# Choice of PSUM banks for the attention score matmuls, and the waits that guard them

A Trainium2 kernel in raw Bass, reviewed for correctness before it was run.

## The reference

~~~python
import numpy as np
import jax
import jax.numpy as jnp
def _softmax(x, axis=-1):
    return jax.nn.softmax(x, axis=axis)
def _gelu(x):
    return jax.nn.gelu(x, approximate=True)
def _silu(x):
    return jax.nn.silu(x)
def _sigmoid(x):
    return jax.nn.sigmoid(x)
def _layernorm(x, axis=-1, eps=1e-05):
    m = jnp.mean(x, axis=axis, keepdims=True)
    v = jnp.var(x, axis=axis, keepdims=True)
    return (x - m) / jnp.sqrt(v + eps)
def _scatter_add(tgt, idx, src, axis=0):
    return tgt.at[idx].add(src)
def _segment_sum(src, seg, n):
    return jax.ops.segment_sum(src, seg, n)
kernel_name = 'mk_xattn_ffn_d1_seqx_r4_ec5ece'
def setup_inputs(seed: int=0):
    np.random.seed(seed)
    _w = jnp.asarray
    def _rec_inputs():
        import jax
        import jax.numpy as jnp
        _rk = jax.random.key(seed)
        x = -0.0002928 + 1 * jax.random.normal(jax.random.fold_in(_rk, 1), (8, 512, 256), jnp.float32)
        _lenS = 512 - jax.random.randint(jax.random.fold_in(_rk, 7), (8,), 0, max(1, 512 // 4) + 1, jnp.int32)
        _lenS2 = 1601 - jax.random.randint(jax.random.fold_in(_rk, 8), (8,), 0, max(1, 1601 // 4) + 1, jnp.int32)
        _ctx_1024P = jax.random.normal(jax.random.fold_in(_rk, 11), (8, 16, 256), jnp.float32)
        _ctx_1024c = jax.random.dirichlet(jax.random.fold_in(_rk, 511), 0.3 * jnp.ones((16,), jnp.float32), (8, 1601))
        _ctx_1024t = jnp.einsum('bsk,bkd->bsd', _ctx_1024c, _ctx_1024P)
        _ctx_1024t = _ctx_1024t * jax.lax.rsqrt(jnp.mean(jnp.square(_ctx_1024t)) + 1e-12) * 0.953939
        ctx_1024 = -1.39393e-06 + 0.999914 * (_ctx_1024t + 0.3 * jax.random.normal(jax.random.fold_in(_rk, 611), (8, 1601, 256), jnp.float32))
        return (x, ctx_1024)
    x, ctx_1024 = _rec_inputs()
    def _L0_xattn_setup():
        import jax, jax.numpy as jnp
        import numpy as np
        EMBED = 256
        HEADS = 16
        HEAD_DIM = EMBED // HEADS
        B, S = (2, 512)
        def _split_heads(x):
            b, s, _ = x.shape
            return x.reshape(b, s, HEADS, HEAD_DIM).transpose(0, 2, 1, 3)
        key = jax.random.key(seed)
        ks = jax.random.split(key, 11)
        sc = 1.0 / np.sqrt(EMBED)
        d = {'query': jax.random.normal(ks[0], (B, S, EMBED), jnp.float32), 'key': jax.random.normal(ks[1], (B, S, EMBED), jnp.float32), 'value': jax.random.normal(ks[2], (B, S, EMBED), jnp.float32), 'Wq': jax.random.normal(ks[3], (EMBED, EMBED), jnp.float32) * sc, 'bq': jnp.zeros((EMBED,), jnp.float32), 'Wk': jax.random.normal(ks[4], (EMBED, EMBED), jnp.float32) * sc, 'bk': jnp.zeros((EMBED,), jnp.float32), 'Wv': jax.random.normal(ks[5], (EMBED, EMBED), jnp.float32) * sc, 'bv': jnp.zeros((EMBED,), jnp.float32), 'Wo': jax.random.normal(ks[6], (EMBED, EMBED), jnp.float32) * sc, 'bo': jnp.zeros((EMBED,), jnp.float32)}
        return d
    _L0_xattn_all = _L0_xattn_setup()
    _L0_xattn_in = {k: v for k, v in _L0_xattn_all.items() if k in ('Wq', 'bq', 'Wk', 'bk', 'Wv', 'bv', 'Wo', 'bo')}
    del _L0_xattn_all
    def _L0_ffn_setup():
        import jax, jax.numpy as jnp
        import numpy as np
        BLOCK = 16
        _GRID = jnp.array([0.0, 0.5, 1.0, 1.5, 2.0, 3.0, 4.0, 6.0], dtype=jnp.float32)
        _MID = jnp.array([0.25, 0.75, 1.25, 1.75, 2.5, 3.5, 5.0], dtype=jnp.float32)
        def fp4_quant_dequant(x):
            shape = x.shape
            xb = x.reshape(shape[:-1] + (shape[-1] // BLOCK, BLOCK))
            scale = jnp.max(jnp.abs(xb), axis=-1, keepdims=True) / 6.0
            scale = jnp.maximum(scale, jnp.float32(1e-12))
            xn = xb / scale
            idx = jnp.searchsorted(_MID, jnp.abs(xn))
            q = _GRID[idx] * jnp.sign(xn) * scale
            return q.reshape(shape)
        def fp4_linear(x, w):
            xq = fp4_quant_dequant(x)
            wq = fp4_quant_dequant(w)
            return jnp.einsum('bsk,nk->bsn', xq, wq)
        key = jax.random.key(seed)
        k1, k2, k3, k4 = jax.random.split(key, 4)
        H, I = (256, 704)
        x = jax.random.normal(k1, (4, 1024, H), dtype=jnp.float32)
        w_gate = jax.random.normal(k2, (I, H), dtype=jnp.float32) * 0.02
        w_up = jax.random.normal(k3, (I, H), dtype=jnp.float32) * 0.02
        w_down = jax.random.normal(k4, (H, I), dtype=jnp.float32) * 0.02
        return {'x': x, 'w_gate': w_gate, 'w_up': w_up, 'w_down': w_down}
    _L0_ffn_all = _L0_ffn_setup()
    _L0_ffn_in = {k: v for k, v in _L0_ffn_all.items() if k in ('w_gate', 'w_up', 'w_down')}
    del _L0_ffn_all
    return {'x': x, 'ctx_1024': ctx_1024, 'L0_xattn_Wq': _L0_xattn_in['Wq'], 'L0_xattn_bq': _L0_xattn_in['bq'], 'L0_xattn_Wk': _L0_xattn_in['Wk'], 'L0_xattn_bk': _L0_xattn_in['bk'], 'L0_xattn_Wv': _L0_xattn_in['Wv'], 'L0_xattn_bv': _L0_xattn_in['bv'], 'L0_xattn_Wo': _L0_xattn_in['Wo'], 'L0_xattn_bo': _L0_xattn_in['bo'], 'L0_ffn_w_gate': _L0_ffn_in['w_gate'], 'L0_ffn_w_up': _L0_ffn_in['w_up'], 'L0_ffn_w_down': _L0_ffn_in['w_down']}
def reference(x, ctx_1024, L0_xattn_Wq, L0_xattn_bq, L0_xattn_Wk, L0_xattn_bk, L0_xattn_Wv, L0_xattn_bv, L0_xattn_Wo, L0_xattn_bo, L0_ffn_w_gate, L0_ffn_w_up, L0_ffn_w_down):
    import jax
    import jax.numpy as jnp
    def _L0_xattn_ref(query, key, value, Wq, bq, Wk, bk, Wv, bv, Wo, bo):
        import jax, jax.numpy as jnp
        import numpy as np
        EMBED = 256
        HEADS = 16
        HEAD_DIM = EMBED // HEADS
        B, S = (2, 512)
        def _split_heads(x):
            b, s, _ = x.shape
            return x.reshape(b, s, HEADS, HEAD_DIM).transpose(0, 2, 1, 3)
        q = _split_heads(query @ Wq.T + bq)
        k = _split_heads(key @ Wk.T + bk)
        v = _split_heads(value @ Wv.T + bv)
        scale = 1.0 / np.sqrt(HEAD_DIM).astype(np.float32)
        attn = jnp.einsum('bhqd,bhkd->bhqk', q, k) * scale
        attn = jax.nn.softmax(attn, axis=-1)
        out = jnp.einsum('bhqk,bhkd->bhqd', attn, v)
        out = out.transpose(0, 2, 1, 3).reshape(query.shape[0], -1, EMBED)
        return out @ Wo.T + bo
    def _L0_ffn_ref(x, w_gate, w_up, w_down):
        import jax, jax.numpy as jnp
        import numpy as np
        BLOCK = 16
        _GRID = jnp.array([0.0, 0.5, 1.0, 1.5, 2.0, 3.0, 4.0, 6.0], dtype=jnp.float32)
        _MID = jnp.array([0.25, 0.75, 1.25, 1.75, 2.5, 3.5, 5.0], dtype=jnp.float32)
        def fp4_quant_dequant(x):
            shape = x.shape
            xb = x.reshape(shape[:-1] + (shape[-1] // BLOCK, BLOCK))
            scale = jnp.max(jnp.abs(xb), axis=-1, keepdims=True) / 6.0
            scale = jnp.maximum(scale, jnp.float32(1e-12))
            xn = xb / scale
            idx = jnp.searchsorted(_MID, jnp.abs(xn))
            q = _GRID[idx] * jnp.sign(xn) * scale
            return q.reshape(shape)
        def fp4_linear(x, w):
            xq = fp4_quant_dequant(x)
            wq = fp4_quant_dequant(w)
            return jnp.einsum('bsk,nk->bsn', xq, wq)
        gate = fp4_linear(x, w_gate)
        y = fp4_linear(x, w_up)
        h = jax.nn.silu(gate) * y
        return fp4_linear(h, w_down)
    x = x + _L0_xattn_ref(_layernorm(x, axis=-1), ctx_1024, ctx_1024, L0_xattn_Wq, L0_xattn_bq, L0_xattn_Wk, L0_xattn_bk, L0_xattn_Wv, L0_xattn_bv, L0_xattn_Wo, L0_xattn_bo)
    x = x + _L0_ffn_ref(_layernorm(x, axis=-1), L0_ffn_w_gate, L0_ffn_w_up, L0_ffn_w_down)
    return x
_drawn_inputs = setup_inputs
def setup_inputs(seed=0):
    import zlib
    import numpy as np
    out = dict(_drawn_inputs(seed))
    spreads = {'L0_xattn_bq': (0.0, 0.407),
     'L0_xattn_bk': (0.0, 0.8),
     'L0_xattn_bv': (0.0, 0.1),
     'L0_xattn_bo': (0.0, 0.1)}
    factors = {}
    for name, (base, spread) in spreads.items():
        noise = np.random.default_rng([zlib.crc32(name.encode()), seed]).standard_normal(out[name].shape)
        drawn = base * np.exp(spread * noise) if base else spread * noise
        out[name] = jnp.asarray(drawn.astype(out[name].dtype))
    for name, factor in factors.items():
        out[name] = (out[name] * factor).astype(out[name].dtype)
    return out
~~~

## The kernel before

This version passed the check below.

Parts that the change does not touch are left out, as marked.

~~~python
import concourse.bass as bass
from concourse import mybir
from contextlib import ExitStack
F32 = mybir.dt.float32
BF16 = mybir.dt.bfloat16
I32 = mybir.dt.int32
ALU = mybir.AluOpType
ACT = mybir.ActivationFunctionType
AX = mybir.AxisListType
B, S, E, T, H, D = 8, 512, 256, 1601, 16, 16
I = 704
NC2 = E // 128
QT = S // 128
NKT = 13
KROWS = [128] * (T // 128) + [T % 128]
KOFF = [sum(KROWS[:i]) for i in range(NKT)]
CW = [401, 400, 400, 400]
COFF = [0, 401, 801, 1201]
TP = 1602
HG = 4
NG = H // HG
STEPS = NG * NKT
NB = 16
NF = (I + 127) // 128
FW = [128] * (I // 128) + ([I % 128] if I % 128 else [])
IH = I // 2
WP = 88
WT = I // WP
WPIECES = 6
SCALE = float(D) ** -0.5
TINY = 1e-12
ROUND = 1.5 * 2.0 ** 22
EXPONENT = 0x7F800000
LN_EPS = 1e-5
K_PARTS = [[0, 0, 1], [0, 1, 2]]
Q_PARTS = [[0, 1, 0], [2, 1, 0]]
HALF = 64
LEAD = 3 * D
MAXROW = LEAD
ROWS = HALF + LEAD
BLOCKS = 6 * 16
BANK = 512
FULL = T // BANK
REST = T - FULL * BANK
PIECES = [0, 2, 6, 10, NKT - 1]
M_HEADS = QT * FULL + 1
M_GROUP = 2 * M_HEADS
M_BATCH = NG * M_GROUP
M_LEAD = 18
CATCH_UP = 2 * M_LEAD - M_GROUP
WIDE = 35
SHIFT = {"next": 2, "early": 1, "att": 0, "late": -1}
PARTS = {"pre": ("early", "next"), "first": ("att", "early", "once", "next"), "loop": ("att", "early", "late"), "last": ("att", "late"), "tail": ("late",)}
SLOTS = {
# ... lines 55 to 107 left out
PRE_SLOTS = {
# ... lines 109 to 116 left out
TAIL_SLOTS = {
# ... lines 118 to 128 left out
}
def slots(kind, n):
    return {"pre": PRE_SLOTS, "tail": TAIL_SLOTS}.get(kind, SLOTS).get(n, ([], []))
PER = {}
# ... lines 133 to 136 left out
PAIRS = (NKT + 1) // 2
PER["ctx2"] = PAIRS
DVE_EXTRA = {
# ... lines 140 to 148 left out
PRE_EXTRA = {
# ... lines 150 to 153 left out
TAIL_EXTRA = {
# ... lines 155 to 160 left out
EXTRAS = {"pre": PRE_EXTRA, "first": DVE_EXTRA, "loop": DVE_EXTRA, "last": DVE_EXTRA, "tail": TAIL_EXTRA}
W_SCALE_AT = {17: 0, 19: 1, 28: 2, 31: 3, 38: 4, 41: 5}
W_POWER_AT = {20: 0, 22: 1, 30: 2, 33: 3, 40: 4, 43: 5}
POOL_WORK = {
# ... lines 165 to 169 left out
PRE_POOL = {9: [("early", "q", 0)], 34: [("early", "q", 1)], **{35 + j: [("early", "k", 4 + j)] for j in range(4)}}
TAIL_POOL = {0: POOL_WORK[0], 6: [("late", "hscaled", 0)], 7: [("late", "hround", 0)], 8: [("late", "hround", 1)], 9: [("late", "hround", 2)]}
LINKS = {"early": 13, "late": 43}
class Iteration:
    def __init__(self, kind, i, ahead):
        self.kind, self.i, self.ahead, self.parts = kind, i, ahead, PARTS[kind]
        if kind == "loop" and self.batch("next") < B:
            self.parts = PARTS[kind] + ("next",)
    def batch(self, part):
        return self.i + (self.ahead + SHIFT[part])
    def count(self, part, per, k):
        return self.batch(part) * per + k
class SharedBanks:
    def __init__(self):
        self.seq = {k: [j for n in range(STEPS) for side in slots(k, n) for j in side if j[2] in p] for k, p in PARTS.items()}
        self.width = {k: {"pre": 3, "tail": 7}.get(k, 1) for k in PARTS}
    def bank(self, kind, job):
        return self.seq[kind].index(job) % self.width[kind]
    def prior(self, kind, job):
        n, w = self.seq[kind].index(job), self.width[kind]
        return self.seq[kind][n - w] if n >= w else None
    def last(self, kind, bank):
        return [j for j in self.seq[kind] if self.bank(kind, j) == bank][-1]
BANKS = SharedBanks()
def xattn_ffn(nc, x, ctx_in, wqT, wkT, wvT, woT, bq, bk, bv, bo, w_gate, w_up, w_down, out, scr_k, scr_q):
    es = ExitStack()
    with es:
        def sb(name, shape, dt=F32):
            return es.enter_context(nc.sbuf_tensor(name, shape, dt))
        def ps(name, shape):
            return es.enter_context(nc.psum_tensor(name, shape, F32))
        def sem(name):
            return es.enter_context(nc.semaphore(name))
        ident = sb("ident", [128, 128])
        wq, wk, wv, wo = (sb(n, [128, NC2, E]) for n in ("wq", "wk", "wv", "wo"))
        one = sb("one", [128, 1])
        bqk, bvc = sb("bqk", [128, 2, NC2]), sb("bvc", [128, NC2])
        bob = sb("bob", [128, E])
        wguT = sb("wguT", [128, NC2, 2 * I])
        wdT = sb("wdT", [128, NF, E])
        cin = sb("cin", [128, NKT * E])
        ctx_rows = cin[:, :].rearrange("p (t n) -> p t n", t=NKT)
        kp = cin[:, 0:3 * TP // 2].bitcast(BF16).rearrange("p (a n) -> p a n", a=3)
        kx = [cin[:, 3 * TP // 2 + 402 * j:3 * TP // 2 + 402 * j + 401] for j in range(2)]
        ctxT = sb("ctxT", [128, NC2, TP])
        qp = sb("qp", [128, 3, S], BF16)
        qx = sb("qx", [128, S])
        kstack = sb("kstack", [ROWS, H, TP], BF16)
        qstack = sb("qstack", [ROWS, H, S], BF16)
        vv = sb("vv", [128, NKT, H // 2, 3 * D])
        vpart = vv[:, :, :, :].rearrange("p t a (b d) -> p t a b d", b=3)
        prob = sb("prob", [128, 2, HG, S])
        xn = sb("xn", [128, QT, E])
        x1 = sb("x1", [128, QT, E])
# ... lines 224 to 239 left out
        ah, sh, rh = (sb(n, [128, QT, I // NB]) for n in ("ah", "sh", "rh"))
        cmx = sb("cmx", [128, 2, HG, QT * (FULL + 1)])
        nmx = sb("nmx", [128, 2, HG * QT])
        nmf, nmr = sb("nmf", [HG * QT, 128]), sb("nmr", [HG * QT, 128])
        nmp = sb("nmp", [HG * QT, 2, 3, 128], BF16)
        tiny = sb("tiny", [128, QT * E // NB])
# ... lines 246 to 271 left out
        s_out = sem("s_out")
        def need(eng, s, value):
            if value > 0:
                eng.wait_ge(s, value)
        def iterations(eng, body):
            body(Iteration("pre", 0, -1))
            body(Iteration("first", 0, 0))
            for i in range(B - 2):
                body(Iteration("loop", i, 1))
            body(Iteration("last", 0, B - 1))
            body(Iteration("tail", 0, B))
        def jobs(it, n, side):
            return [j for j in slots(it.kind, n)[side] if j[2] in it.parts]
        def job_count(it, job):
            kind, j, part = job
            if kind == "ctx2":
# ... lines 288 to 295 left out
        def guest(it, job):
            if job[0] != "v" or it.kind == "pre":
                return None
            part = {"early": "next", "att": "early"}[job[2]]
            return ("ctxT", job[1], part) if part in it.parts else None
        def job_bank(it, job):
            if job[0] == "ctxT":
                return misc[:, 2 * 128:]
            b = BANKS.bank(it.kind, job)
            return misc[:, :] if b == 0 else st[:, b - 1, :] if b < 3 else mx[:, (b - 3) // 2, (b - 3) % 2, :]
        def maxima(it, n):
            part, first, number = ("early", 2 * (n - STEPS + M_LEAD), 2) if n >= STEPS - M_LEAD else ("att", 2 * (n + M_LEAD), 2)
            if it.kind == "first" and n < CATCH_UP:
                first, number = M_GROUP + 3 * n, 3
            if part not in it.parts or it.kind == "pre" and first >= M_GROUP:
                return []
            found = []
            for q in range(first, first + number):
                g, j = divmod(q, M_GROUP)
                pair, piece = divmod(j, M_HEADS)
                found.append((part, q, g, j, 2 * pair, piece))
            return found
        def score_bank(it, n, pair, h):
            return mx[:, 0, h, :] if it.kind == "last" and n >= WIDE and pair else st[:, h, :]
        def rows_rounding(it, k):
            return mt[:, 0:512] if it.kind == "tail" else ht[:, :, :].rearrange("p t n -> p (t n)")[:, 512 * k:512 * (k + 1)]
        def raw_piece(p):
            rows, n = (WP, 4 * E) if p < 4 else (128, I)
            return ht[0:rows, :, :].rearrange("p t n -> p (t n)")[:, 1024 * (p % 2):1024 * (p % 2) + n], rows, n
        def piece_rounding(p):
            _, rows, n = raw_piece(p)
            return mt[0:rows, 0:n] if p % 2 == 0 else rowsT[:, :, :].rearrange("p c n -> p (c n)")[0:rows, 0:n]
        def piece_scales(p):
            rows, n = (WP, 4 * E) if p < 4 else (128, I)
            return [a[0:rows, :, :].rearrange("p t n -> p (t n)")[:, 64 * (p % 2):64 * (p % 2) + n // NB] for a in (ah, sh, rh)]
        def blocks(ap):
            return ap.rearrange("p (a c) -> p a c", c=NB)
        def over(sc):
            return sc.unsqueeze(2).to_broadcast([sc.shape[0], sc.shape[1], NB])
        block = es.enter_context(nc.Block())
        @block.sync
        def _(sp):
            def x_in(it, part):
                need(sp, full["xnT"], it.count(part, 2, 0))
                if "late" in it.parts:
                    sp.wait_ge(free["gate"], it.count("late", 2 * QT, 2 * QT))
                sp.dma_start(xn[:, :, :], x[it.batch(part), :, :].rearrange("(t p) n -> p t n", p=128)).then_inc(s_x, 16)
            def ctx_in_rows(it, part):
                bi, n1 = it.batch(part), (NKT - 1) * 128
                for n in range(len(CW)):
                    need(sp, k_out[n], it.count(part, 32, 0))
                for piece, (t0, t1) in enumerate(zip(PIECES, PIECES[1:])):
                    sp.dma_start(ctx_rows[:, t0:t1, :], ctx_in[bi, t0 * 128:t1 * 128, :].rearrange("(t p) n -> p t n", p=128)).then_inc(s_ctx[piece], 16)
                sp.dma_start(ctx_rows[0:KROWS[-1], NKT - 1, :], ctx_in[bi, n1:T, :]).then_inc(s_ctx[-1], 16)
            def maxima_in(it, g, part):
                sp.wait_ge(nmp_ready, it.count(part, NG, g + 1))
                for a in range(3):
                    sp.dma_start(qstack[MAXROW + a:MAXROW + a + 1, HG * g:HG * (g + 1), :], nmp[:, g % 2, a, :]).then_inc(nm_row[g], 16)
            def queries_out(it, m):
                sp.wait_ge(q_split, it.count("early", 2, m + 1))
                for g in (2 * m, 2 * m + 1):
                    for blocks_in in q_stack[g]:
                        need(sp, blocks_in, it.count("early", BLOCKS, 0))
                sp.dma_start(scr_q[m * 128:(m + 1) * 128, :, :], qp[:, :, :]).then_inc(q_out, 16)
            def keys_out(it, m, pieces):
                for n in pieces:
                    w = CW[n]
                    if n == 0:
                        for g in (2 * m, 2 * m + 1):
                            for blocks_in in k_stack[g]:
                                need(sp, blocks_in, it.count("early", BLOCKS, 0))
                    sp.wait_ge(k_split[m], it.count("early", 4, n + 1))
                    sp.dma_start(scr_k[m * 128:(m + 1) * 128, :, COFF[n]:COFF[n] + w], kp[:, :, COFF[n]:COFF[n] + w]).then_inc(k_out[n], 16)
            def scores_read(it, g, part):
                need(sp, st_full, it.count("att", HG * STEPS, HG * NKT * (g + 1) if part == "early" else 0))
            def queries_in(it, g, part):
# ... lines 372 to 374 left out
                for rest in range(2):
                    for par in range(2):
                        for j, a in enumerate(Q_PARTS[rest]):
                            row = HALF * (par ^ rest) + D * j
                            sp.dma_start(qstack[row:row + D, HG * g + par:HG * (g + 1):2, :], src[:, HG * g + par:HG * (g + 1):2, a, :]).then_inc(q_stack[g][rest], 16)
            def keys_in(it, g, part):
                scores_read(it, g, part)
# ... lines 382 to 384 left out
                for rest in range(2):
                    for par in range(2):
                        for j, a in enumerate(K_PARTS[rest]):
                            row = HALF * (par ^ rest) + D * j
                            sp.dma_start(kstack[row:row + D, HG * g + par:HG * (g + 1):2, 0:T],
                                         src[:, HG * g + par:HG * (g + 1):2, a, :]).then_inc(k_stack[g][rest], 16)
            def values_in(it, g, part):
                sp.wait_ge(pvs_done, it.count(part, NG, g + 1))
# ... lines 393 to 471 left out
                    queries_in(it, 2, "early")
                    keys_in(it, 2, "early")
                if has_late:
                    rows_out(it, 2)
                    rows_out(it, 3)
                if has_att:
                    residual_in(it)
                if has_early:
                    maxima_in(it, 0, "early")
            iterations(sp, body)
            sp.wait_ge(s_out, B * QT * 16)
        @block.tensor
        def _(pe):
            mm, turn = nc.tensor.matmul, nc.tensor.transpose
            def rows_T(o, c, rows):
                for t in range(QT):
                    last = turn(o[:, t * 128:(t + 1) * 128], rows[:, t, c * 128:(c + 1) * 128], ident[:, :])
                return last
            def body(it):
                def shared(job):
                    kind, j, part = job
                    prior = BANKS.prior(it.kind, job)
                    if prior is not None and prior[0] == "down0":
                        pass
                    elif prior is not None:
                        pe.wait_ge(free[prior[0]], job_count(it, prior))
                        if guest(it, prior):
                            pe.wait_ge(free["ctxT"], job_count(it, guest(it, prior)))
                    elif it.kind == "first":
                        before = BANKS.last("pre", 0)
                        pe.wait_ge(free[before[0]], it.count("att", PER[before[0]], before[1] + 1))
                    elif it.kind in ("loop", "last"):
                        before = BANKS.last("loop", 0)
                        assert before == BANKS.last("first", 0) and before[0] == "v" and before[2] == "early"
                        pe.wait_ge(free["v"], it.count("att", NKT, before[1] + 1))
                        if "early" in it.parts:
                            pe.wait_ge(free["ctxT"], tiles_turned(it, "early", before[1] + 1))
                    elif it.kind == "tail":
                        before = BANKS.last("last", 0)
                        assert before[2] == "late"
                        if BANKS.bank("tail", job) == 0:
                            pe.wait_ge(free[before[0]], (B - 2) * PER[before[0]] + before[1] + 1)
                        else:
                            pe.wait_ge(exp_done[HG - 1], B * STEPS)
                            pe.wait_ge(max_free, B * M_BATCH)
                    o = job_bank(it, job)
                    def c(per, k):
                        return it.count(part, per, k)
                    if kind == "ctx2":
                        if 2 * j in PIECES:
                            pe.wait_ge(s_ctx[PIECES.index(2 * j)], 32 if part == "once" else 16)
                        for kt in range(2 * j, min(2 * j + 2, NKT)):
                            for h in range(NC2):
                                w, off = KROWS[kt], h * E + KOFF[kt] - KOFF[2 * j]
                                last = turn(o[:, off:off + w], ctx_rows[0:w, kt, h * 128:(h + 1) * 128], ident[0:w, 0:w])
                    elif kind == "xnT":
                        if j == 0:
                            pe.wait_ge(xn_ready, c(1, 1))
                        last = rows_T(o, j, xn)
                    elif kind == "q":
                        if it.kind == "pre":
                            pe.wait_ge(s_wk, 6 * 16)
                        if j == 0:
                            pe.wait_ge(free["xnT"], c(2, 2))
                        for h in range(NC2):
                            last = mm(o, wq[:, h, j * 128:(j + 1) * 128], xnT[:, h, :], start=(h == 0), stop=(h == NC2 - 1))
                    elif kind == "k":
                        m, n = divmod(j, 4)
                        w = CW[n]
                        if it.kind == "pre" and j == 0:
                            pe.wait_ge(s_wk, 6 * 16)
                        piece = min(p for p in range(7) if (KOFF + [T] * 2)[2 * p + 2] >= COFF[n] + w)
                        if j < 4 and it.kind == "pre":
                            pe.wait_ge(free["ctx2"], piece + 1)
                        elif j == 0:
                            pe.wait_ge(free["ctxT"], tiles_turned(it, "early", NKT))
                            if it.kind == "first":
                                pe.wait_ge(free["ctx2"], PAIRS + 4)
                        for h in range(NC2):
                            last = mm(o[:, 0:w], wk[:, h, m * 128:(m + 1) * 128], ctxT[:, h, COFF[n]:COFF[n] + w], start=(h == 0), stop=(h == NC2 - 1))
                    elif kind == "v":
                        if it.kind == "pre" and j == 0:
                            pe.wait_ge(free["ctx2"], PAIRS)
                            pe.wait_ge(s_w, 5 * 16)
                        w = KROWS[j]
                        for h in range(NC2):
                            last = mm(o[0:w, 0:E], ctxT[:, h, KOFF[j]:KOFF[j] + w], wv[:, h, :], start=(h == 0), stop=(h == NC2 - 1))
                    elif kind == "bob":
                        pe.wait_ge(bvl_ready, 1)
                        for h in range(NC2):
                            last = mm(o[:, 0:E], bvl[:, h, :], wo[:, h, :], start=(h == 0), stop=(h == NC2 - 1))
                    elif kind == "nm":
                        pe.wait_ge(nmx_ready, c(NG, j + 1))
# ... lines 565 to 585 left out
                    elif kind == "hqT":
# ... lines 587 to 589 left out
                        elif half == 0:
                            pe.wait_ge(hq_ready, c(QT, t + 1))
                        for n, f in enumerate(range(4 * half, min(4 * half + 4, NF))):
                            last = turn(o[0:FW[f], n * 128:(n + 1) * 128], ht[:, t, f * 128:f * 128 + FW[f]], ident[:, :])
                    elif kind == "down0":
                        pe.wait_ge(free["hqT"], c(2 * QT, 2 * j + 1))
                        for f in range(NF // 2):
                            mm(o[:, 0:E], hqT[0:FW[f], f, :], wdT[0:FW[f], f, :], start=(f == 0), stop=False)
                        return
                    elif kind == "down":
                        if it.kind == "tail":
                            pe.wait_ge(free["hqT"], c(2 * QT, 2 * j + 1))
                        for f in range(0 if it.kind == "tail" else NF // 2, NF):
                            if f == (4 if it.kind == "tail" else NF // 2):
                                pe.wait_ge(free["hqT"], c(2 * QT, 2 * j + 2))
                            last = mm(o[:, 0:E], hqT[0:FW[f], f, :], wdT[0:FW[f], f, :], start=(f == 0), stop=(f == NF - 1))
                    else:
                        p, half = divmod(j, 2)
                        raw, rows, _ = raw_piece(p)
                        pe.wait_ge(wq_done, p + 1)
                        if p < 4:
                            for k in range(4):
                                last = turn(o[:, k * WP:(k + 1) * WP], raw[:, k * E + half * 128:k * E + (half + 1) * 128], ident[0:WP, 0:WP])
                        else:
                            for n, f in enumerate(range(4 * half, min(4 * half + 4, NF))):
                                last = turn(o[0:FW[f], n * 128:(n + 1) * 128], raw[:, f * 128:f * 128 + FW[f]], ident[:, :])
                    last.then_inc(full[kind], 1)
                    if guest(it, job):
                        context_tile(guest(it, job))
                def context_tile(job):
                    _, j, part = job
                    if j in PIECES or j == 8 and it.kind == "first":
                        pe.wait_ge(s_ctx[max(p for p in range(len(PIECES)) if PIECES[p] <= j)], it.count(part, 16, 16))
                    w, o = KROWS[j], job_bank(it, job)
                    for h in range(NC2):
                        last = turn(o[:, h * 128:h * 128 + w], ctx_rows[0:w, j, h * 128:(h + 1) * 128], ident[0:w, 0:w])
                    last.then_inc(full["ctxT"], 1)
                def scores(n, pair):
                    g, kt = divmod(n, NKT)
                    if it.kind == "first" and n == 0 and pair == 0:
                        for b in range(1, 3):
                            before = BANKS.last("pre", b)
                            pe.wait_ge(free[before[0]], before[1] + 1)
                    if kt == 0 and pair == 0:
                        pe.wait_ge(nm_row[g], it.count("att", 48, 48))
                        for rest in range(2):
                            pe.wait_ge(k_stack[g][rest], it.count("att", BLOCKS, BLOCKS))
                            pe.wait_ge(q_stack[g][rest], it.count("att", BLOCKS, BLOCKS))
                    wide = it.kind == "last" and n >= WIDE
                    if wide and n == WIDE and pair:
                        pe.wait_ge(max_free, B * M_BATCH)
                    for h in range(2):
                        hd = HG * g + 2 * pair + h
                        if not wide or n == WIDE and pair == 0:
                            need(pe, exp_done[2 * (1 - pair) + h], it.count("att", STEPS, n + pair))
                        elif n > WIDE:
                            pe.wait_ge(exp_done[2 * pair + h], it.count("att", STEPS, n))
                        mm(score_bank(it, n, pair, h)[0:KROWS[kt], :], kstack[:, hd, KOFF[kt]:KOFF[kt] + KROWS[kt]], qstack[:, hd, :], start=True, stop=True).then_inc(st_full, 1)
                def pair_products(job):
                    part, q, g, j, h0, piece = job
                    if j == 0:
                        pe.wait_ge(k_stack[g][0], it.count(part, BLOCKS, BLOCKS))
                        pe.wait_ge(q_stack[g][0], it.count(part, BLOCKS, BLOCKS))
                    need(pe, max_free, it.count(part, M_BATCH, q - 1))
                    t, n = divmod(piece, FULL)
                    tiles = [(t, n * BANK, BANK, 0)] if piece < M_HEADS - 1 else [(t, FULL * BANK, REST, t * REST) for t in range(QT)]
                    for t, k0, w, at in tiles:
                        for par in range(2):
                            hd, r0 = HG * g + h0 + par, HALF * par
                            last = mm(mx[:, q % 2, par, at:at + w], qstack[r0:r0 + LEAD, hd, t * 128:(t + 1) * 128], kstack[r0:r0 + LEAD, hd, k0:k0 + w], start=True, stop=True)
                    last.then_inc(max_full, 1)
                def weighted(n, part):
                    g, kt = divmod(n, NKT)
                    w = KROWS[kt]
                    if kt == 0:
                        need(pe, pvs_done, it.count(part, NG, g))
                    if it.kind == "first" and n == 0:
                        pe.wait_ge(s_ones, 1)
                    if n == 0 or 8 <= n < NKT:
                        pe.wait_ge(free["v"], it.count(part, NKT, n + 1 if n else 8))
                    pe.wait_ge(exp_done[HG - 1], it.count(part, STEPS, n + 1))
                    for h in range(HG):
                        last = mm(pvb[2 * D * h:2 * D * (h + 1), :], vv[0:w, kt, (HG * g + h) // 2, D * (h % 2):D * (h % 2 + 2)], prob[0:w, n % 2, h, :], start=(kt == 0), stop=(kt == NKT - 1))
                    last.then_inc(pv_done, 1)
                has_att, has_late = "att" in it.parts, "late" in it.parts
                if it.kind == "pre":
                    pe.wait_ge(s_const, 1)
                for n in range(STEPS):
                    if has_att:
                        scores(n, 0)
                    for job in jobs(it, n, 0):
                        shared(job)
                    if has_att:
                        scores(n, 1)
# ... lines 684 to 686 left out
                    for job in jobs(it, n, 1):
                        shared(job)
                    if n and has_att:
                        weighted(n - 1, "att")
                    elif n == 0 and has_late:
                        weighted(STEPS - 1, "late")
                    for job in products[2:]:
                        pair_products(job)
            iterations(pe, body)
        @block.scalar
        def _(act):
# ... lines 698 to 716 left out
            def body(it):
                def take(job):
# ... lines 719 to 722 left out
                    def c(per, k):
                        return it.count(part, per, k)
                    act.wait_ge(full[kind], job_count(it, job))
                    if guest(it, job):
                        act.wait_ge(full["ctxT"], job_count(it, guest(it, job)))
                    if kind == "ctx2":
                        if part == "once":
# ... lines 730 to 760 left out
                    elif kind == "nm":
                        need(act, nmp_ready, c(NG, j))
                        last = copy(nmf[:, :], src[0:HG * QT, 0:128])
                    elif kind == "xqT":
                        last = copy(rowsT[:, :, 256 * j:256 * (j + 1)], src.rearrange("p (c n) -> p c n", c=NC2))
                    elif kind == "gate":
                        if j >= 2:
                            act.wait_ge(free["gate"], c(2 * QT, j - 1))
                        activate(th[j % 2], src[:, 0:IH], ACT.Tanh, scale=0.5).then_inc(tanh_done, 1)
                        return
                    elif kind == "hqT":
                        t, half = divmod(j, 2)
                        if half == 0:
                            need(act, full["down"], c(QT, t))
                        if half == 0:
                            last = copy(hqT[:, 0:4, :], src.rearrange("p (f n) -> p f n", f=4))
# ... lines 777 to 779 left out
                    else:
                        p, half = divmod(j, 2)
                        if p < 4:
                            first = (p // 2) * I + (p % 2) * IH
                            last = copy(wguT[:, half, first:first + IH], src[:, 0:IH])
                        else:
                            cols = slice((p - 4) * 128, (p - 3) * 128)
# ... lines 787 to 790 left out
                                last = copy(wdT[0:FW[5], 5, cols], src[0:FW[5], 128:256])
                    last.then_inc(free[kind], 1)
                    if kind == "wT" and j in (1, 3, 5, 7):
                        raw_in(j // 2 + 2)
                    if guest(it, job):
                        take(guest(it, job))
                def first_queries():
                    act.wait_ge(c_link, 4)
                    act.wait_ge(q_out, 16)
                    src = scr_q.rearrange("(h i) a n -> i h a n", i=D)
                    for rest in range(2):
                        for par in range(2):
                            for j, a in enumerate(Q_PARTS[rest]):
                                row = HALF * (par ^ rest) + D * j
                                act.dma_start(qstack[row:row + D, par:HG:2, :], src[:, par:HG:2, a, :]).then_inc(q_stack[0][rest], 16)
                def exps(n, pair):
                    kt = n % NKT
                    if pair == 0:
                        need(act, pv_done, it.count("att", STEPS, n - 1))
                    for h in range(2):
                        act.wait_ge(st_full, it.count("att", HG * STEPS, HG * n + 2 * pair + h + 1))
                        activate(prob[0:KROWS[kt], n % 2, 2 * pair + h, :], score_bank(it, n, pair, h)[0:KROWS[kt], :], ACT.Exp, scale=SCALE).then_inc(exp_done[2 * pair + h], 1)
                def group_out(g, part):
                    act.wait_ge(pv_done, it.count(part, STEPS, NKT * (g + 1)))
                    need(act, values_row[(g - 1) % NG], it.count(part, 128, 128 if g else 0))
                    copy(pvs[:, :], pvb[:, :]).then_inc(pvs_done, 1)
                    if it.kind == "tail":
                        act.wait_ge(pvs_done, it.count(part, NG, NG))
                        for h in range(HG):
                            row, weights = HALF + D * h, 2 * D * h + D * (1 - h % 2)
                            act.dma_start(sums[row:row + D, :], pvs[weights:weights + D, :]).then_inc(values_row[g], 16)
                has_att, has_late = "att" in it.parts, "late" in it.parts
                for n in range(STEPS):
                    if has_att:
                        exps(n, 0)
                    for job in jobs(it, n, 0):
                        take(job)
                    if it.kind == "pre" and n == 14:
                        first_queries()
                        act.wait_ge(q_stack[0][1], BLOCKS)
                        act.wait_ge(k_stack[0][1], BLOCKS)
                        weights_in()
                    if it.kind == "first" and n == 4:
                        raw_in(0)
                        raw_in(1)
# ... lines 836 to 845 left out
        def _(dve):
# ... lines 847 to 852 left out
            def below(ap):
                return v.scalar_tensor_tensor(ap, ap, 1.0 - 2.0 ** -24, ap, op0=ALU.mult, op1=ALU.min)
            def body(it):
                made = {"next": 0, "early": 0, "late": 0, "once": 0}
# ... lines 857 to 865 left out
                def maximum(job):
                    part, q, g, j, h0, piece = job
                    dve.wait_ge(max_full, it.count(part, M_BATCH, q + 1))
                    products = mx[:, q % 2, :, :]
                    t, n = divmod(piece, FULL)
                    if piece < M_HEADS - 1:
                        at = t * (FULL + 1) + n
                        v.tensor_reduce(cmx[:, g % 2, h0:h0 + 2, at:at + 1], products, op=ALU.max, axis=AX.X).then_inc(max_free, 1)
                    else:
                        v.tensor_reduce(cmx[:, g % 2, h0:h0 + 2, FULL::FULL + 1], products[:, :, 0:QT * REST].rearrange("p h (t n) -> p h t n", t=QT),
                                        op=ALU.max, axis=AX.X).then_inc(max_free, 1)
                    if j == M_GROUP - 1:
                        dve.wait_ge(max_free, it.count(part, M_BATCH, q + 1))
                        v.tensor_reduce(nmx[:, g % 2, :].rearrange("p (h t) -> p h t", h=HG), cmx[:, g % 2, :, :].rearrange("p h (t n) -> p h t n", t=QT),
                                        op=ALU.max, axis=AX.X, negate=True).then_inc(nmx_ready, 1)
                def take(job):
                    kind, j, part = job
# ... lines 883 to 885 left out
                    def c(per, k):
                        return it.count(part, per, k)
                    dve.wait_ge(full[kind], 1 if part == "once" else job_count(it, job))
                    if kind == "bob":
                        v.tensor_tensor(bob[:, :], bob[:, :], src[:, 0:E], ALU.add).then_inc(free["bob"], 1)
# ... lines 891 to 1068 left out
        def _(pool):
# ... lines 1070 to 1104 left out
            def body(it):
                def split(whole, parts, step, before, done):
                    g_.tensor_tensor(whole, whole, parts[:, 0, :], ALU.subtract).then_inc(step, 1)
                    pool.wait_ge(step, before(1))
                    g_.tensor_tensor(parts[:, 1, :], whole, one[:, 0:1].to_broadcast([128, whole.shape[-1]]), ALU.mult).then_inc(step, 1)
                    pool.wait_ge(step, before(2))
                    g_.tensor_tensor(parts[:, 2, :], whole, parts[:, 1, :], ALU.subtract).then_inc(done, 1)
                def work(part, what, k):
# ... lines 1113 to 1176 left out
_INS = [("x", "x"), ("ctx_in", "ctx_1024"), ("wqT", "L0_xattn_Wq"), ("wkT", "L0_xattn_Wk"), ("wvT", "L0_xattn_Wv"), ("woT", "L0_xattn_Wo"),
        ("bq", "L0_xattn_bq"), ("bk", "L0_xattn_bk"), ("bv", "L0_xattn_bv"), ("bo", "L0_xattn_bo"),
        ("w_gate", "L0_ffn_w_gate"), ("w_up", "L0_ffn_w_up"), ("w_down", "L0_ffn_w_down")]
def kernel(**inputs):
# ... lines 1181 to 1186 left out
    for name, key in _INS:
# ... lines 1188 to 1190 left out
        args.append(nc.dram_tensor(name, a.shape, _mybir.dt.from_np(a.dtype), kind="ExternalInput").ap())
    out = nc.dram_tensor("out", (B, S, E), _mybir.dt.float32, kind="ExternalOutput").ap()
    scr_k = nc.dram_tensor("scr_k", (E, 3, T), _mybir.dt.bfloat16, kind="Internal").ap()
    scr_q = nc.dram_tensor("scr_q", (E, 3, S), _mybir.dt.bfloat16, kind="Internal").ap()
# ... lines 1195 to 1198 left out
~~~

## The change

The score matmuls alternated between the two `st` banks, with two `mx` banks added late in the "last" iteration. The change builds a static plan, `ScoreBanks`, that gives each score tile the least recently used bank. In "first" and "last" it may also use `misc` in steps that carry no shared job, and in "last" it may use the two `mx` banks from step 35. Each tile records the previous user of its bank, so the tensor engine waits for that user alone and can run further ahead of the exponentials.

~~~diff
--- before.py
+++ after.py
@@ -190,8 +190,27 @@
         return self.seq[kind][n - w] if n >= w else None
     def last(self, kind, bank):
         return [j for j in self.seq[kind] if self.bank(kind, j) == bank][-1]
 BANKS = SharedBanks()
+class ScoreBanks:
+    def __init__(self):
+        self.bank, self.before, self.last, self.job_after = {}, {}, {}, {}
+        for kind in ("first", "loop", "last"):
+            turn, user, shared = {0: -2, 1: -1}, {}, None
+            for n in range(STEPS):
+                step = [[j for j in side if j[2] in PARTS[kind]] for side in slots(kind, n)]
+                banks = [0, 1] + [2] * (kind != "loop" and not any(step)) + [3, 4] * (kind == "last" and n >= WIDE)
+                for h in range(HG):
+                    b = min(banks, key=lambda c: turn.get(c, -3))
+                    self.bank[kind, n, h], self.before[kind, n, h] = b, shared if b == 2 else user.get(b)
+                    turn[b], user[b] = HG * n + h, (n, h)
+                    if b == 2:
+                        shared = (n, h)
+                    if h % 2:
+                        for job in step[h // 2]:
+                            self.job_after[kind, job], shared = shared, job
+            self.last[kind] = user
+SCORES = ScoreBanks()
 def xattn_ffn(nc, x, ctx_in, wqT, wkT, wvT, woT, bq, bk, bv, bo, w_gate, w_up, w_down, out, scr_k, scr_q):
     es = ExitStack()
     with es:
         def sb(name, shape, dt=F32):
@@ -314,10 +333,11 @@
                 g, j = divmod(q, M_GROUP)
                 pair, piece = divmod(j, M_HEADS)
                 found.append((part, q, g, j, 2 * pair, piece))
             return found
-        def score_bank(it, n, pair, h):
-            return mx[:, 0, h, :] if it.kind == "last" and n >= WIDE and pair else st[:, h, :]
+        def score_bank(it, n, h):
+            b = SCORES.bank[it.kind, n, h]
+            return st[:, b, :] if b < 2 else misc[:, :] if b == 2 else mx[:, 0, b - 3, :]
         def rows_rounding(it, k):
             return mt[:, 0:512] if it.kind == "tail" else ht[:, :, :].rearrange("p t n -> p (t n)")[:, 512 * k:512 * (k + 1)]
         def raw_piece(p):
             rows, n = (WP, 4 * E) if p < 4 else (128, I)
@@ -489,9 +509,11 @@
                 return last
             def body(it):
                 def shared(job):
                     kind, j, part = job
-                    prior = BANKS.prior(it.kind, job)
+                    prior, scored = BANKS.prior(it.kind, job), SCORES.job_after.get((it.kind, job))
+                    if scored is not None and len(scored) == 2:
+                        pe.wait_ge(exp_done[scored[1]], it.count("att", STEPS, scored[0] + 1))
                     if prior is not None and prior[0] == "down0":
                         pass
                     elif prior is not None:
                         pe.wait_ge(free[prior[0]], job_count(it, prior))
@@ -508,12 +530,12 @@
                             pe.wait_ge(free["ctxT"], tiles_turned(it, "early", before[1] + 1))
                     elif it.kind == "tail":
                         before = BANKS.last("last", 0)
                         assert before[2] == "late"
+                        pe.wait_ge(exp_done[HG - 1], B * STEPS)
                         if BANKS.bank("tail", job) == 0:
                             pe.wait_ge(free[before[0]], (B - 2) * PER[before[0]] + before[1] + 1)
                         else:
-                            pe.wait_ge(exp_done[HG - 1], B * STEPS)
                             pe.wait_ge(max_free, B * M_BATCH)
                     o = job_bank(it, job)
                     def c(per, k):
                         return it.count(part, per, k)
@@ -634,18 +656,22 @@
                         pe.wait_ge(nm_row[g], it.count("att", 48, 48))
                         for rest in range(2):
                             pe.wait_ge(k_stack[g][rest], it.count("att", BLOCKS, BLOCKS))
                             pe.wait_ge(q_stack[g][rest], it.count("att", BLOCKS, BLOCKS))
-                    wide = it.kind == "last" and n >= WIDE
-                    if wide and n == WIDE and pair:
-                        pe.wait_ge(max_free, B * M_BATCH)
-                    for h in range(2):
-                        hd = HG * g + 2 * pair + h
-                        if not wide or n == WIDE and pair == 0:
-                            need(pe, exp_done[2 * (1 - pair) + h], it.count("att", STEPS, n + pair))
-                        elif n > WIDE:
-                            pe.wait_ge(exp_done[2 * pair + h], it.count("att", STEPS, n))
-                        mm(score_bank(it, n, pair, h)[0:KROWS[kt], :], kstack[:, hd, KOFF[kt]:KOFF[kt] + KROWS[kt]], qstack[:, hd, :], start=True, stop=True).then_inc(st_full, 1)
+                    for h in (2 * pair, 2 * pair + 1):
+                        hd, b = HG * g + h, SCORES.bank[it.kind, n, h]
+                        before = SCORES.before[it.kind, n, h]
+                        if b >= 3 and before is None:
+                            pe.wait_ge(max_free, B * M_BATCH)
+                        elif before is None and it.kind != "first":
+                            m, k = SCORES.last["first" if it.kind == "loop" and it.i == 0 else "loop"][b]
+                            pe.wait_ge(exp_done[k], it.count("att", STEPS, m + 1 - STEPS))
+                        elif before is not None and len(before) == 2:
+                            m, k = before
+                            pe.wait_ge(exp_done[k], it.count("att", STEPS, m + 1))
+                        elif before is not None:
+                            pe.wait_ge(free[before[0]], job_count(it, before))
+                        mm(score_bank(it, n, h)[0:KROWS[kt], :], kstack[:, hd, KOFF[kt]:KOFF[kt] + KROWS[kt]], qstack[:, hd, :], start=True, stop=True).then_inc(st_full, 1)
                 def pair_products(job):
                     part, q, g, j, h0, piece = job
                     if j == 0:
                         pe.wait_ge(k_stack[g][0], it.count(part, BLOCKS, BLOCKS))
@@ -808,9 +834,9 @@
                     if pair == 0:
                         need(act, pv_done, it.count("att", STEPS, n - 1))
                     for h in range(2):
                         act.wait_ge(st_full, it.count("att", HG * STEPS, HG * n + 2 * pair + h + 1))
-                        activate(prob[0:KROWS[kt], n % 2, 2 * pair + h, :], score_bank(it, n, pair, h)[0:KROWS[kt], :], ACT.Exp, scale=SCALE).then_inc(exp_done[2 * pair + h], 1)
+                        activate(prob[0:KROWS[kt], n % 2, 2 * pair + h, :], score_bank(it, n, 2 * pair + h)[0:KROWS[kt], :], ACT.Exp, scale=SCALE).then_inc(exp_done[2 * pair + h], 1)
                 def group_out(g, part):
                     act.wait_ge(pv_done, it.count(part, STEPS, NKT * (g + 1)))
                     need(act, values_row[(g - 1) % NG], it.count(part, 128, 128 if g else 0))
                     copy(pvs[:, :], pvb[:, :]).then_inc(pvs_done, 1)
~~~

## The check

The check is the build for the chip, then a run in the instruction-level simulator with its race detector on. The run must end, and the outputs must be finite and agree with the reference within bounds. The ways it can end:

A. it passes
B. a data race: two accesses to the same memory (SBUF, PSUM or DRAM) that nothing orders, a PSUM bank conflict among them
C. a semaphore race: a wait that different increments can meet, or an increment or clear that is not ordered with a wait and can change what the wait sees
D. deadlock or hang: instructions wait on each other for ever, whether the build finds the cycle, the simulator stops, or the run times out
E. NaN or inf turns up in an output or on the way
F. wrong values: finite, but they differ from the reference by more than the check allows
G. a read of memory that was never written or still holds another tile's data, or an access out of bounds
H. the build refuses the kernel: no space, an operand or instruction that the hardware rules do not allow, or a check of the builder such as low-precision accumulation
I. the chip stops the program with an error

## The review, before the run

**`misc`, shared job followed by a score (least trusted).**
- The new branch in `scores` is `elif before is not None: pe.wait_ge(free[before[0]], job_count(it, before))`.
- A "v" job may carry a guest. `context_tile` writes `misc[:, 2 * 128:]` behind the value product.
- ScalarE's `take` increments `free["v"]` with the first copy. Only afterwards does it run `take(guest(it, job))`, which reads columns 256 and up and then increments `free["ctxT"]`.
- `shared` knows this. After waiting for `prior` it adds `if guest(it, prior): pe.wait_ge(free["ctxT"], ...)`. The score path has no such wait.
- In "first" every "v" job has a guest: "att" takes "early", and "early" takes "next". Both parts are in `PARTS["first"]`.
- If a step without jobs follows a "v" job, its first score normally takes bank 2, the least recently used. It then writes all 512 columns while the guest copy may still be reading.
- No other wait helps. `weighted(n-2)` in step n-1 waits only for exponentials of step n-2, which ScalarE runs before that take. The Trainium skill's PSUM page makes this a bank collision as well as an overwrite.
- The fault needs a step of "first" that is empty right after a "v". `SLOTS` is not shown. It serves all three kinds, and "first" drops every late job, so a late-only step becomes empty. Thirteen "v" jobs fall near the start and end of the iteration, so such a neighbour is likely but not certain.

**`misc`, score followed by a job.** `job_after` holds the last score, and `shared` waits on `exp_done[scored[1]]` at `scored[0] + 1`. The old `free` wait stays. Safe.

**Edges between iterations.**
- A bank-2 score before any job in "first" would have no wait. In "last" it would look up `SCORES.last["loop"][2]`, which does not exist. Both need step 0 to be empty. The hidden table fills 53 lines, which fits 52 entries and a brace, so step 0 probably has a job.
- The first shared job of "loop" does not wait for trailing bank-2 scores of "first". The assertion that the last job there is an early "v" suggests step 51 is occupied.
- The first tail job on each bank now waits `exp_done[HG - 1]` at 8·52 = 416. ScalarE reaches that without needing tail work.

**`st` banks.**
- "loop" uses only 0 and 1, so its last users are (51,2) and (51,3). The wait is batch·52 + 51 + 1 − 52 = batch·52, as before.
- For `i == 0` the wait uses the table of "first" and becomes m + 1, which is right for batch 0.
- "first" keeps its waits on pre banks 1 and 2.

**`mx` banks.** Maxima of "last" end at n = 33 with q = 103, so max_free reaches 8·104 = 832. The first use at n ≥ 35 waits for exactly that. Later uses wait for their own exponential. Safe.

**Reader agreement.** `exps` calls `score_bank(it, n, 2 * pair + h)` and the producer passes the same full head index. `st_full` still rises in head order.

**Deadlock.** Every score waits on an earlier score or job. With three banks (n,3) may wait for exponential (n,0), which needs `weighted(n-2)`, already issued in step n-1. A score between "down0" and "down" would be fatal, but it needs an empty step of "last" between two consecutive jobs.

**Numerics, shapes and dtypes.** Each bank holds 512 fp32 columns, and every score has `start=True, stop=True`. The arithmetic is unchanged.

Chances: A 41%, B 46%, C 2%, D 4%, E 1%, F 1%, G 1%, H 3%, I 1%.

Forecast: B.

## The result

The version failed with a data race.

~~~text
PsumBankConflict: PSUM bank conflict (core 0): PE WRITE(misc) and the earlier Activation READ(misc) both use PSUM bank 6, partitions 0-31, and nothing orders them: the earlier instruction is Activation instruction #93 and engine PE is only synchronized with Activation instructions through #92. Two engines may not access one 2048-byte PSUM bank within the same 32-partition quadrant at the same time, reads included and whether or not their bytes overlap (here partitions 0-127 on Activation and 0-127 on PE): the bank is one single-ported RAM per partition and the hardware does not arbitrate. On trn2 the NEFF runs to completion and NRT reports TRAINIUM_NC_ERROR_TYPE_PSUM_COLLISION (NRT_EXEC_COMPLETED_WITH_ERR, code 1004), a colliding read can return corrupted data and a colliding Activation or DVE write is mostly dropped; measured for every pairing of a PE write, an Activation read or write and a DVE read or write in one block, clean across quadrants and across banks. Order the two with a semaphore wait, or put them on different banks. (neuron-cc's scheduler fences such pairs, in a pass concourse does not run; Tile serializes the accesses to each PSUM bank.)
Prior Instruction I-13068 : ACT TensorCopy wait:S[v_full]>=13 out=[dt.float32@ctxT_set+1536:[[3204, 128], [1602, 2], [1, 65]]] in=[dt.float32@misc_set+256:[[512, 128], [128, 2], [1, 65]]]  update:S[ctxT_free]++1
Current Instruction I-2283 :  PE Matmult wait:S[v_free]>=13 out=[dt.float32@misc_set:[[512, 128], [1, 512]]] in=[dt.bfloat16@qstack_set:[[8192, 112], [1, 512]], dt.bfloat16@kstack_set+640:[[25632, 112], [1, 128]]] start_tensor_calc=True stop_tensor_calc=True tile_size=(128, 128) tile_position=(0, 0)  update:S[st_full]++1
~~~

## The repair

A later version passed the same check. Against the failing version:

~~~diff
--- before.py
+++ after.py
@@ -664,18 +664,20 @@
                             pe.wait_ge(max_free, B * M_BATCH)
                         elif before is None and it.kind != "first":
                             m, k = SCORES.last["first" if it.kind == "loop" and it.i == 0 else "loop"][b]
                             pe.wait_ge(exp_done[k], it.count("att", STEPS, m + 1 - STEPS))
                         elif before is not None and len(before) == 2:
                             m, k = before
                             pe.wait_ge(exp_done[k], it.count("att", STEPS, m + 1))
                         elif before is not None:
                             pe.wait_ge(free[before[0]], job_count(it, before))
+                            if guest(it, before):
+                                pe.wait_ge(free["ctxT"], job_count(it, guest(it, before)))
                         mm(score_bank(it, n, h)[0:KROWS[kt], :], kstack[:, hd, KOFF[kt]:KOFF[kt] + KROWS[kt]], qstack[:, hd, :], start=True, stop=True).then_inc(st_full, 1)
                 def pair_products(job):
                     part, q, g, j, h0, piece = job
                     if j == 0:
                         pe.wait_ge(k_stack[g][0], it.count(part, BLOCKS, BLOCKS))
                         pe.wait_ge(q_stack[g][0], it.count(part, BLOCKS, BLOCKS))
                     need(pe, max_free, it.count(part, M_BATCH, q - 1))
                     t, n = divmod(piece, FULL)
                     tiles = [(t, n * BANK, BANK, 0)] if piece < M_HEADS - 1 else [(t, FULL * BANK, REST, t * REST) for t in range(QT)]
~~~

## Why

**Where the fault sits.** The new branch in `scores` waits only for the job that last used the bank:

`elif before is not None:`
`pe.wait_ge(free[before[0]], job_count(it, before))`

For a "v" job with a guest, `free["v"]` does not mean that `misc` is idle. `context_tile` turns a guest tile into `job_bank(it, job)`, which is `misc[:, 2 * 128:]`, straight behind the value product. On ScalarE, `take` runs `last.then_inc(free[kind], 1)` for the "v" job first. Only then does it run `take(guest(it, job))`, which reads the upper half of `misc` and raises `free["ctxT"]`.

**Which score and which job.**
- The matmul reads `kstack_set+640`. One head spans TP = 1602 columns, so the head is 0, and 640 = 5·128 = KOFF[5]. That is group 0, key tile 5: step n = 5, h = 0.
- It carries `S[v_free]>=13`. In "first", "att" is batch 0, so the job is `("v", 12, "att")` with 0·13 + 12 + 1 = 13. A "v" job of any later batch would need at least 14, and "loop" never gives a score bank 2.
- Its guest is `("ctxT", 12, "early")`. The ScalarE copy agrees: it writes `ctxT_set+1536`, which is KOFF[12], and 65 columns per half, which is KROWS[12].
- Bank 2 is offered only when `not any(step)`, so step 5 of "first" holds no job. Had step 4 been empty too, one of its four heads would have taken bank 2, and `before` would have been a score. So the value job is the last job of step 4.

**Order of events.** In step 4 TensorE issues the value product and the guest transposes. ScalarE copies the values, raises `free["v"]` to 13 and goes on to the guest copy, instruction #93. TensorE may now pass its wait, which covers ScalarE only "through #92". `weighted(3)`, issued at the end of step 4, waits for the exponentials of step 3, which ScalarE runs before this take.

The score matmul then writes columns 0 to 511 of `misc`, while #93 may still read columns 256 to 320 and 384 to 448. The tool reports both instructions on PSUM bank 6 with nothing ordering them.

**The repair.** It adds two lines to that branch:

`if guest(it, before):`
`pe.wait_ge(free["ctxT"], job_count(it, guest(it, before)))`

This is the rule `shared` already applies to `prior`. The guest copy itself raises `ctxT_free`, so the score cannot start before ScalarE has finished reading. That is a cure and not only a quieter check, because both the bank conflict and the overwrite are ordered away. Where `guest` returns `None`, as for every "v" job in "last", nothing is added. No other line changes, and the repaired version passed. The bank plan, the edges between iterations and the tail waits are not part of this fault.

**Not settled.** The tool prints `S[v_full]>=13` as the wait on the guest copy. The code that would explain why that wait sits there is among the lines left out. The run stopped at this conflict, so it does not show what the outputs would have been, or whether another step of "first" would also have tripped.

## On a chip

Yes, it could do harm. The Trainium skill's PSUM page says the hardware does not arbitrate two engines on one bank and quadrant: the run ends with status 1004 and a colliding read mostly returns wrong data. Even without a cycle-level collision, the code lets the score overwrite columns the guest copy has yet to read, which would spoil the last context tile of batch 1; whether the two would overlap in time on a given chip is not shown.

## The review in hindsight

The review forecast the right letter and named the cause exactly. The deciding step was comparing the new wait in `scores` with the existing pair in `shared`: "The score path has no such wait." It also saw that `free["v"]` rises before the guest copy, and that `weighted(n-2)` gives no cover.

What it could not close was whether an empty step of "first" follows a "v" job directly, since the body of `SLOTS` is left out. It said so and held B at 46% against 41% for a pass. The run shows the neighbour exists: value job 12 in step 4, then the empty step 5.

One visible line supports the review's remark that "v" jobs fall near the start of the iteration, though it does not settle the doubt. In `scores`' companion `weighted`, `if n == 0 or 8 <= n < NKT` waits tile by tile for values 8 to 12. That puts those "att" value jobs early in the iteration, where late-only steps emptied by "first" could follow.

## What to carry to other kernels

When a buffer gains a new user, find every existing place that waits before reusing it and carry over all of its waits, not only the first. A semaphore that says one job is done does not say the bank is idle when a second job rides in the same bank and is read after that increment. In PSUM, check this per bank and quadrant: the Trainium skill's PSUM page says that disjoint columns of one bank still collide within the same quadrant.
